# A change to a kernel

A Trainium2 kernel in raw Bass. Each change is traced through the code before it is run; then its result is given, and at the end why.

## The inputs

The reference program's inputs, by name, type and shape:

~~~text
x: float32 [16, 256, 256]
ctx_768: float32 [16, 120, 192]
mask_BxS_bf1: bool [16, 256]
mask_BxS2_bf1: bool [16, 120]
L0_xattn_Wq: float32 [256, 512]
L0_xattn_Wk: float32 [192, 512]
L0_xattn_Wv: float32 [192, 512]
L0_xattn_Wo: float32 [512, 256]
L0_xattn_bo: float32 [256]
L0_ffn_weight: float32 [256, 256]
L0_ffn_bias: float32 [256]
L1_xattn_w_q: float32 [256, 256]
L1_xattn_b_q: float32 [256]
L1_xattn_w_k: float32 [192, 256]
L1_xattn_b_k: float32 [256]
L1_xattn_w_v: float32 [192, 256]
L1_xattn_b_v: float32 [256]
L1_xattn_w_o: float32 [256, 256]
L1_xattn_b_o: float32 [256]
L1_ffn_gate_w: float32 [16, 256]
L1_ffn_expert_w: float32 [16, 256, 256]
L1_ffn_expert_b: float32 [16, 256]
L2_xattn_Wq: float32 [256, 1024]
L2_xattn_Wk: float32 [192, 1024]
L2_xattn_Wv: float32 [192, 1024]
L2_xattn_Wout: float32 [1024, 256]
L2_xattn_bout: float32 [256]
L2_ffn_ternary_weight: int32 [256, 256]
L2_ffn_bias: float32 [256]
L2_ffn_act_scale: float32 []
L3_xattn_Wq: float32 [256, 128]
L3_xattn_Wk: float32 [192, 128]
L3_xattn_Wv: float32 [192, 256]
L3_xattn_W_film_in: float32 [256, 512]
L3_xattn_b_film_in: float32 [512]
L3_xattn_W_film_out: float32 [256, 512]
L3_xattn_b_film_out: float32 [512]
L3_xattn_g_norm_in: float32 [256]
L3_xattn_b_norm_in: float32 [256]
L3_xattn_g_norm_out: float32 [256]
L3_xattn_b_norm_out: float32 [256]
L3_xattn_g_ffn: float32 [256]
L3_xattn_b_ffn: float32 [256]
L3_xattn_W1: float32 [256, 1024]
L3_xattn_b1: float32 [1024]
L3_xattn_W2: float32 [1024, 256]
L3_xattn_b2: float32 [256]
L3_xattn_log_dt: float32 [256]
L3_xattn_A_re: float32 [256, 64]
L3_xattn_A_im: float32 [256, 64]
L3_xattn_C_re: float32 [256, 64]
L3_xattn_C_im: float32 [256, 64]
L3_xattn_D_skip: float32 [256]
L3_xattn_mod_gate: float32 []
L3_ffn_Wr: float32 [8, 256]
L3_ffn_Wqkv: float32 [8, 256, 384]
L3_ffn_Wo: float32 [8, 128, 256]
~~~

## The kernel

This version passes the check below. Parts that the changes do not touch are left out, as marked.

~~~python
from contextlib import ExitStack
import numpy as np
import concourse.bass as bass
from concourse import mybir
F32 = mybir.dt.float32
BF16 = mybir.dt.bfloat16
F32R = mybir.dt.float32r
I32 = mybir.dt.int32
U32 = mybir.dt.uint32
U8 = mybir.dt.uint8
ALU = mybir.AluOpType
ACT = mybir.ActivationFunctionType
AX = mybir.AxisListType
P = 128
B, S, D = 16, 256, 256
NCTX, DC = 120, 192
LANES = S // P
TILES = B * LANES
DK = D // P
CP = DC // 2
# ... lines 21 to 24 left out
        self.sem, self.base = sem, 0
    def count(self, n):
        return self.base + n + 1
class Chain:
    def __init__(self, eng, sem):
        self.eng, self.sem, self.n = eng, sem, 0
    def restart(self):
        if self.n:
            self.eng.sem_clear(self.sem)
        self.n = 0
    def restart_always(self):
        self.eng.sem_clear(self.sem)
        self.n = 0
    def link(self, instruction):
        self.n += 1
        instruction.then_inc(self.sem, 1)
        self.eng.wait_ge(self.sem, self.n)
def program(nc, io, out, stages):
    with ExitStack() as ctx:
        whole = Whole(nc, io, ctx)
        load_x(nc, whole)
        held, held_for_one = ctx.enter_context(ExitStack()), ctx.enter_context(ExitStack())
        for lifetime, stage in stages:
# ... lines 48 to 59 left out
class Whole:
    def __init__(self, nc, io, ctx):
        self.nc, self.io = nc, io
        self.x_res = ctx.enter_context(nc.sbuf_tensor("x_res", [P, TILES + 1, D], F32))
        self.ident = ctx.enter_context(nc.sbuf_tensor("ident", [P, P], F32))
        self.ident16 = ctx.enter_context(nc.sbuf_tensor("ident16", [P, P], BF16))
        self.ones = ctx.enter_context(nc.sbuf_tensor("ones", [P, P], F32))
# ... lines 67 to 71 left out
        self.psum = ctx.enter_context(nc.psum_tensor("psum", [P, 8, 512], F32))
        self.counters = {}
        self.held = {}
        self.ctx = ctx
        self.chains = {e: ctx.enter_context(nc.semaphore(f"{e}_chain")) for e in ("dve", "pool", "act")}
    def counter(self, name):
        if name not in self.counters:
            self.counters[name] = Counter(self.ctx.enter_context(self.nc.semaphore(name)))
        return self.counters[name]
    def lane(self, s):
        return self.psum[:, 4 * s:4 * s + 4, :]
    def advance(self, **events):
        for name, n in events.items():
            self.counters[name].base += n
# ... lines 86 to 88 left out
def load_x(nc, w):
    loaded = w.counter("inputs_loaded")
    for name in LOOKED_BACK:
        w.counter(name).base = HEAD_START
    with nc.Block() as block:
        @block.sync
        def _(sp):
            for name in LOOKED_BACK:
                sp.sem_inc(w.counter(name).sem, HEAD_START)
# ... lines 98 to 102 left out
            sp.dma_start(w.ident[:, :], w.io["ident"]).then_inc(loaded.sem, 16)
            sp.wait_ge(loaded.sem, 16 * 5)
        @block.vector
        def _(dve):
            dve.memset(w.ones[:, :], 1.0)
            dve.memset(w.x_res[:, TILES, :], 0.0)
            dve.memset(w.neg_half[:, :], -0.5)
            dve.memset(w.eps[:, :], LN_EPS)
            dve.wait_ge(loaded.sem, 16 * 5)
            dve.tensor_copy(w.ident16[:, :], w.ident[:, :])
    loaded.base += 16 * 5
def store_x(nc, w, out):
    stored = w.counter("output_stored")
    with nc.Block() as block:
        @block.sync
        def _(sp):
            out_tiles = out.rearrange("b (l p) d -> p (b l) d", p=P)
            step = TILES // 4
            for c in range(4):
                sp.dma_start(out_tiles[:, c * step:(c + 1) * step, :],
                             w.x_res[:, c * step:(c + 1) * step, :]).then_inc(stored.sem, 16)
            sp.wait_ge(stored.sem, 16 * 4)
def layernorm_stats(dve, w, chain, u, s):
    chain.link(dve.bn_stats(w.stats[:, s, :], w.x_res[:, u, :]))
    dve.bn_aggr(w.mean_var[:, s, :], w.stats[:, s, :]).then_inc(w.counter("stats_ready").sem, 1)
def layernorm_rstd(pool, w, chain, u, s):
    pool.wait_ge(w.counter("stats_ready").sem, w.counter("stats_ready").count(u))
    chain.link(pool.tensor_tensor(w.rstd[:, s:s + 1], w.mean_var[:, s, 1:2], w.eps[:, 0:1], ALU.add))
    pool.tensor_tensor(w.rstd[:, s:s + 1], w.rstd[:, s:s + 1], w.neg_half[:, 0:1],
                       ALU.pow).then_inc(w.counter("rstd_ready").sem, 1)
def layernorm_apply(dve, w, xn, u, s):
    dve.wait_ge(w.counter("rstd_ready").sem, w.counter("rstd_ready").count(u))
    return dve.tensor_scalar(xn, w.x_res[:, u, :], w.mean_var[:, s, 0:1], w.rstd[:, s:s + 1],
                             ALU.subtract, ALU.mult)
def transpose_tile(pe, w, xn, bank, ident):
# ... lines 138 to 143 stand in the diff
    parts = inner // P
    per = P // pad
    scale = float(dim) ** -0.5
    def prefetch(nc, w, ctx):
        io = w.io
        def sb(name, shape, dt=F32):
            return ctx.enter_context(nc.sbuf_tensor(f"{tag}_{name}", shape, dt))
        wq = sb("wq", [P, DK, inner])
        wk = sb("wk", [CP, 2, inner])
        wv = sb("wv", [CP, 2, inner])
        wo = sb("wo", [P, parts, D])
        bo = sb("bo", [2, D])
        ctx_t = sb("ctx_t", [CP, 2, B, NCTX])
        bq = sb("bq", [P, parts])
        bk = sb("bk", [P, parts])
        bv = sb("bv", [2, inner])
        padded = pad != dim
        biased = q_b is not None
        cleared = w.counter("weights_cleared")
        loaded = w.counter(f"{tag}_weights_loaded")
        loads = []
        if padded:
            for k in range(DK):
                loads.append((wq[:, k, :].rearrange("p (h e) -> p h e", e=pad)[:, :, 0:dim],
                              io[q_w][k * P:(k + 1) * P, :].rearrange("p (h e) -> p h e", e=dim)))
            for k in range(2):
                for dst, src in ((wk, io[k_w]), (wv, io[v_w])):
                    loads.append((dst[:, k, :].rearrange("p (h e) -> p h e", e=pad)[:, :, 0:dim],
# ... lines 172 to 190 left out
        with nc.allow_non_contiguous_dma(reason="padded weights"), nc.Block() as block:
            @block.sync
            def _(sp):
                if padded:
                    sp.wait_ge(cleared.sem, cleared.count(0))
                for dst, src in loads:
                    sp.dma_start(dst, src).then_inc(loaded.sem, 16)
            @block.gpsimd
            def _(pool):
                if padded:
                    for t in (wq, wk, wv, wo):
                        pool.memset(t[:, :, :], 0.0)
                    for t in (bq, bk):
                        pool.memset(t[:, :], 0.0)
                    pool.memset(bv[:, :], 0.0).then_inc(cleared.sem, 1)
        if padded:
            cleared.base += 1
        w.held[tag] = (wq, wk, wv, wo, bo, ctx_t, bq, bk, bv, 16 * len(loads))
    def stage(nc, w, ctx):
        def sb(name, shape, dt=F32):
            return ctx.enter_context(nc.sbuf_tensor(f"{tag}_{name}", shape, dt))
        wq, wk, wv, wo, bo, ctx_t, bq, bk, bv, all_loaded = w.held[tag]
        loaded = w.counter(f"{tag}_weights_loaded")
# ... lines 214 to 218 left out
        is_low = sb("is_low", [2, 1])
        ones_r = sb("ones_r", [2, P], F32R)
        ctx_b = sb("ctx_b", [CP, 2, NCTX])
        k_t = sb("k_t", [P, parts, NCTX])
        v = sb("v", [NCTX, inner])
        xn = sb("xn", [P, LANES, D])
        xn_t = sb("xn_t", [P, DK, P])
        q_t = sb("q_t", [P, parts, P])
        top = sb("top", [P, per, parts])
        total = sb("total", [P, per, parts])
        prob = sb("prob", [P, LANES, per, parts, NCTX])
        prob_t = sb("prob_t", [NCTX, per, parts, P])
        attn_t = sb("attn_t", [P, parts, P])
        sig = w.counter
        ctx_copied, k_psum, k_ready, v_psum, v_ready = (
            sig(n) for n in ("ctx_copied", "k_psum", "k_ready", "v_psum", "v_ready"))
        xn_ready, xn_t_psum, xn_t_ready = sig("xn_ready"), sig("xn_t_psum"), sig("xn_t_ready")
        q_psum, q_ready = sig("q_psum"), sig("q_ready")
        scores_psum, shifted, exped = sig("scores_psum"), sig("shifted"), sig("exped")
        normalised, rows_split = sig("normalised"), sig("rows_split")
        prob_t_psum, prob_t_ready = sig("prob_t_psum"), sig("prob_t_ready")
        attn_psum, attn_ready = sig("attn_psum"), sig("attn_ready")
        out_psum, x_updated = sig("out_psum"), sig("x_updated")
        scores = w.psum[:, 0:per, 0:parts * NCTX].rearrange("p r (k j) -> p r k j", j=NCTX)
        softmax_is_long = per > 2
        def turns(eng, turn):
            def some(t):
                return lambda ahead: 0 <= t + ahead < TILES
# ... lines 247 to 425 left out
        w.advance(rows_split=1, **{name: TILES for name in (
            "stats_ready", "rstd_ready", "xn_ready", "xn_t_psum", "xn_t_ready", "q_psum", "q_ready",
            "scores_psum", "shifted", "exped", "normalised", "attn_psum", "attn_ready", "out_psum",
            "x_updated")})
        w.advance(prob_t_psum=TILES * per, prob_t_ready=TILES * per)
# ... lines 431 to 434 left out
        io = w.io
        def sb(name, shape, dt=F32):
            return ctx.enter_context(nc.sbuf_tensor(f"{tag}_{name}", shape, dt))
        w_t = sb("w_t", [P, DK, D], BF16)
        w_scale = sb("w_scale", [P, D])
        bias = sb("bias", [P, D])
        prepare(nc, w, sb, w_t, w_scale, bias)
        xn = sb("xn", [P, LANES, D])
# ... lines 443 to 448 left out
        sig = w.counter
        xn_ready, xn_t_psum, xn_t_ready = sig("xn_ready"), sig("xn_t_psum"), sig("xn_t_ready")
        out_psum, x_updated, x_biased = sig("out_psum"), sig("x_updated"), sig("x_biased")
        def turns(eng, turn):
            def some(t):
                return lambda ahead: 0 <= t + ahead < TILES
# ... lines 455 to 516 left out
            def _(act):
                def turn(t, s, exists):
                    if exists(1):
                        act.wait_ge(xn_t_psum.sem, xn_t_psum.count(t + 1))
                        act.activation(x_qt[:, 1 - s, :, :], w.lane(1 - s)[:, 0, 0:P].bitcast(BF16)
                                       .rearrange("p (k t) -> p k t", t=P), ACT.Copy).then_inc(xn_t_ready.sem, 1)
                turns(act, turn)
# ... lines 524 to 548 left out
    loaded, quantised, turned = w.counter("weights_loaded"), w.counter("w_quantised"), w.counter("w_turned")
    all_loaded = loaded.base + 32
    with nc.Block() as block:
        @block.sync
        def _(sp):
            sp.dma_start(weight[:, :, :], w.io["L0_ffn_weight"].rearrange("(m p) n -> p m n", p=P)
                         ).then_inc(loaded.sem, 16)
            sp.dma_start(bias[:, :], w.io["L0_ffn_bias"].partition_broadcast(P)).then_inc(loaded.sem, 16)
            sp.wait_ge(loaded.sem, all_loaded)
# ... lines 558 to 590 left out
    loaded.base = all_loaded
    w.advance(w_quantised=1, w_turned=1)
def prepare_ternary(nc, w, sb, w_t, w_scale, bias):
    weight = sb("weight", [P, DK, D], I32)
    loaded = w.counter("weights_loaded")
    all_loaded = loaded.base + 48
    with nc.Block() as block:
        @block.sync
        def _(sp):
            sp.dma_start(weight[:, :, :], w.io["ternary_t"].rearrange("(k p) n -> p k n", p=P)
                         ).then_inc(loaded.sem, 16)
            sp.dma_start(bias[:, :], w.io["L2_ffn_bias"].partition_broadcast(P)).then_inc(loaded.sem, 16)
            sp.dma_start(w_scale[:, 0:1], w.io["act_scale"].partition_broadcast(P)).then_inc(loaded.sem, 16)
            sp.wait_ge(loaded.sem, all_loaded)
        @block.vector
        def _(dve):
            chain = Chain(dve, w.chains["dve"])
            dve.wait_ge(loaded.sem, all_loaded)
            chain.link(dve.tensor_scalar(w_scale[:, 0:1], w_scale[:, 0:1], 1e-5, None, ALU.max))
            chain.link(dve.reciprocal(w_scale[:, 1:2], w_scale[:, 0:1]))
            chain.link(dve.tensor_scalar(w_t[:, :, :], weight[:, :, :], -1.0, None, ALU.add))
            chain.restart()
    loaded.base = all_loaded
EXPERTS = 16
# ... lines 615 to 617 left out
def place_experts(nc, w, ctx):
    w.held["experts"] = ctx.enter_context(nc.sbuf_tensor("moe_we", [P, DK, EXPERTS, D], F32))
# ... lines 620 to 623 left out
        def _(sp):
            for c in range(CUTS):
                for k in range(DK):
                    sp.dma_start(we[:, k, c * EC:(c + 1) * EC, :],
                                 w.io["expert_t"][k * P:(k + 1) * P, c * EC:(c + 1) * EC, :]
                                 ).then_inc(w.counter(f"cut{c}_loaded").sem, 16)
def experts_stage(nc, w, ctx):
    io = w.io
    def sb(name, shape, dt=F32):
        return ctx.enter_context(nc.sbuf_tensor(f"moe_{name}", shape, dt))
# ... lines 634 to 640 left out
    ones_r = sb("ones_r", [P, P], F32R)
    is_low = sb("is_low", [2, 1])
    iota = sb("iota", [P, EXPERTS])
    xn = sb("xn", [P, LANES, D])
    xn_t = sb("xn_t", [P, LANES, DK, P])
    xn_high = sb("xn_high", [P, LANES, DK, P], F32R)
    xn_low = sb("xn_low", [P, LANES, DK, P], F32R)
    top = sb("top", [P, LANES])
    e = sb("e", [P, LANES, EXPERTS])
    total = sb("total", [P, LANES])
# ... lines 651 to 657 left out
    sig = w.counter
    loaded = sig("weights_loaded")
# ... lines 660 to 663 left out
    xn_ready, xn_t_psum, xn_t_ready = sig("xn_ready"), sig("xn_t_psum"), sig("xn_t_ready")
    parts_ready = sig("xn_parts_ready")
    gate_psum, shifted, exped = sig("scores_psum"), sig("shifted"), sig("exped")
# ... lines 667 to 671 left out
        def _(sp):
            sp.dma_start(gate[:, :, :], io["gate_t"].rearrange("(k p) e -> p k e", p=P)).then_inc(loaded.sem, 16)
            sp.dma_start(iota[:, :], io["iota"][0:EXPERTS].partition_broadcast(P)).then_inc(loaded.sem, 16)
            for row in range(2):
                sp.dma_start(be[row:row + 1, :, :], io["L1_ffn_expert_b"].rearrange("(a e) n -> a e n", a=1)
                             ).then_inc(loaded.sem, 16)
# ... lines 678 to 831 left out
    loaded.base = few_loaded
# ... lines 833 to 835 left out
    w.advance(expert_psum=TILES * PAIRS, gated_ready=TILES * PAIRS, gated_used=TILES * PAIRS,
              we_high_ready=CUTS, we_low_ready=CUTS, expert_bias_ready=1, expert_bias_cleared=1)
def global_attention_stage(nc, w, ctx):
    heads, dim = 8, 128
    scale = 1.5 * float(dim) ** -0.5
    chunk = 4 * NCTX
    chunks = B // 4
    KEYS = B * NCTX
    KT = KEYS // P
    QT = 4
    QW = QT * P
# ... lines 847 to 851 left out
    io = w.io
    def sb(name, shape, dt=F32):
        return ctx.enter_context(nc.sbuf_tensor(f"global_{name}", shape, dt))
    ctx_t = sb("ctx_t", [CP, 2, KEYS])
    xn = sb("xn", [P, LANES, D])
    xn_t = sb("xn_t", [P, DK, TILES * P])
    bout = sb("bout", [P, D])
    wk = sb("wk", [CP, 2, dim])
    wv = sb("wv", [CP, 2, dim])
    wq = sb("wq", [P, DK, dim])
    wo = sb("wo", [P, D])
# ... lines 863 to 865 left out
    prob = sb("prob", [P, 2, QT, KEYS])
    part_sum = sb("part_sum", [P, 2, QT, chunks])
    inverse = sb("inverse", [P, 2, QT])
    top = sb("top", [P, chunks])
    bias = sb("bias", [P, 2])
    prob_t_high, prob_t_low = (sb(n, [P, RING, QW], F32R) for n in ("prob_t_high", "prob_t_low"))
    attn_t = sb("attn_t", [P, QW])
    sig = w.counter
    loaded, bout_loaded = sig("weights_loaded"), sig("bout_loaded")
    kv_loaded, wq_loaded, wo_loaded = sig("kv_weights_loaded"), sig("wq_loaded"), sig("wo_loaded")
    xn_ready, xn_t_psum, xn_t_ready = sig("xn_ready"), sig("xn_t_psum"), sig("xn_t_ready")
    k_psum, k_high_ready, k_ready = sig("k_psum"), sig("k_high_ready"), sig("k_ready")
    v_psum, v_high_ready, v_ready = sig("v_psum"), sig("v_high_ready"), sig("v_ready")
    q_psum, q_high_ready, q_ready = sig("q_psum"), sig("q_high_ready"), sig("q_ready")
    scores_psum, bias_ready, exped = sig("scores_psum"), sig("shifted"), sig("exped")
    prob_t_psum, high_ready, low_ready = sig("prob_t_psum"), sig("prob_t_high_ready"), sig("prob_t_low_ready")
    attn_psum, attn_ready = sig("attn_psum"), sig("attn_ready")
    out_psum, x_updated = sig("out_psum"), sig("x_updated")
    def over_tiles(eng, turn):
        def some(t):
            return lambda ahead: 0 <= t + ahead < TILES
# ... lines 887 to 895 left out
        def _(sp):
            sp.dma_start(bout[:, :], io["L2_xattn_bout"].partition_broadcast(P)).then_inc(bout_loaded.sem, 16)
            sp.dma_start(ctx_t[:, :, :], io["ctx_t"].rearrange("(k p) b j -> p k (b j)", p=CP)
                         ).then_inc(loaded.sem, 16)
# ... lines 900 to 928 left out
        def _(act):
            def turn(t, s, exists):
                if exists(1):
                    act.wait_ge(xn_t_psum.sem, xn_t_psum.count(t + 1))
                    act.activation(xn_t[:, :, bass.ds((t + 1) * P, P)], w.lane(1 - s)[:, 0, 0:D]
                                   .rearrange("p (k t) -> p k t", t=P), ACT.Copy).then_inc(xn_t_ready.sem, 1)
            over_tiles(act, turn)
        @block.tensor
        def _(pe):
            def turn(t, s, exists):
                if exists(1):
                    if exists(-1):
                        pe.wait_ge(xn_t_ready.sem, xn_t_ready.count(t - 1))
                    pe.wait_ge(xn_ready.sem, xn_ready.count(t + 1))
                    transpose_tile(pe, w, xn[:, 1 - s, :], w.lane(1 - s)[:, 0, :],
                                   w.ident[:, :]).then_inc(xn_t_psum.sem, 1)
            over_tiles(pe, turn)
# ... lines 946 to 1149 left out
            def turn(n, par, k):
                for j in range(QT):
                    last = pe.transpose(w.psum[:, 4 + k % 2, j * P:(j + 1) * P],
                                        prob[:, par, j, k * P:(k + 1) * P], w.ident[:, :])
                last.then_inc(prob_t_psum.sem, 1)
# ... lines 1155 to 1245 left out
    w.advance(shifted=heads * TILES, scores_psum=heads * TILES * chunks, exped=heads * TILES * chunks)
    w.advance(**{name: heads * QUADS * KT for name in ("prob_t_psum", "prob_t_high_ready", "prob_t_low_ready")})
    w.advance(out_psum=heads * QUADS * 2, x_updated=heads * QUADS * 2)
# ... lines 1249 to 1255 left out
def spectral_kernel(nc, w, ctx):
    io = w.io
# ... lines 1258 to 1260 left out
    sig = w.counter
    loaded, gathered = sig("weights_loaded"), sig("lags_gathered")
# ... lines 1263 to 1265 left out
    with ExitStack() as once, nc.Block() as block:
        def sb(name, shape):
            return once.enter_context(nc.sbuf_tensor(f"ssm_{name}", shape, F32))
# ... lines 1269 to 1271 left out
        r, turn, tan, cos, sin, half = (sb(n, [P, D]) for n in ("r", "turn", "tan", "cos", "sin", "half"))
# ... lines 1273 to 1281 left out
        all_loaded = loaded.base + 16 * n_loads
# ... lines 1283 to 1406 left out
    loaded.base = all_loaded
    gathered.base += 16 * GROUP * B_PARTS
    w.advance(ssm_dve=5, ssm_act=10, states_made=1, lag_psum=1, lag_copied=B_PARTS, spectra_psum=1)
    return by_cos, by_sin, by_last
def selective_stage(nc, w, ctx):
    heads, dim, top_k = 4, 32, 32
# ... lines 1413 to 1415 left out
    scale = float(dim) ** -0.5
    io = w.io
    by_cos, by_sin, by_last = spectral_kernel(nc, w, ctx)
    def sb(name, shape, dt=F32):
        return ctx.enter_context(nc.sbuf_tensor(f"sel_{name}", shape, dt))
    wq = sb("wq", [P, DK, heads * dim])
    wk = sb("wk", [CP, 2, heads * dim])
    wv = sb("wv", [CP, 2, D])
# ... lines 1424 to 1427 left out
    is_low = sb("is_low", [2, 1])
    ones_r = sb("ones_r", [2, P], F32R)
    rows = {n: sb(n, [P, D]) for n in ("g_norm_in", "b_norm_in", "g_ffn", "b_ffn", "g_norm_out", "b_norm_out",
                                       "b2", "D_skip")}
# ... lines 1432 to 1441 left out
    ctx_t = sb("ctx_t", [CP, 2, B, NCTX])
    ctx_b = sb("ctx_b", [CP, 2, NCTX])
    k_t = sb("k_t", [P, NCTX])
    v = sb("v", [NCTX, D])
    xl_t = sb("xl_t", [P, DK, LANES, P])
    q_t = sb("q_t", [P, LANES, P])
    score = sb("score", [P, heads, LANES, NCTX])
    rest = sb("rest", [P, heads, LANES, NCTX])
    top = sb("top", [P, heads, LANES])
    best = sb("best", [P, heads, LANES, 8])
    total = sb("total", [P, heads, LANES])
# ... lines 1453 to 1469 left out
    sig = w.counter
    loaded = sig("weights_loaded")
# ... lines 1472 to 1490 left out
    all_loaded = loaded.base + 16 * len(loads)
# ... lines 1492 to 1518 left out
        _, mean_var, r = norms[half]
# ... lines 1520 to 1522 left out
    with nc.allow_non_contiguous_dma(reason="biases by partition"), nc.Block() as block:
        @block.sync
        def _(sp):
            for dst, src in loads:
                sp.dma_start(dst, src).then_inc(loaded.sem, 16)
            for dst, src in late_loads:
                sp.dma_start(dst, src).then_inc(late_loaded.sem, 16)
# ... lines 1530 to 1537 left out
                    pool.tensor_copy(ctx_b[:, :, :], ctx_t[:, :, i, :]).then_inc(c_["ctx_copied"].sem, 1)
# ... lines 1539 to 1626 left out
                        "p (l t) -> p l t", t=P)).then_inc(c_["q_ready"].sem, 1)
# ... lines 1628 to 1858 left out
def chosen_attention_stage(nc, w, ctx):
    experts, slots, hp, rotate = 8, 32, 128, 64
    scale = float(hp) ** -0.5
    HALF = experts // 2
    GROUPS = 2
    io = w.io
    N = B * slots
    def sb(name, shape, dt=F32):
        return ctx.enter_context(nc.sbuf_tensor(f"cho_{name}", shape, dt))
# ... lines 1868 to 1903 left out
        def _(sp):
            sp.dma_start(wr[:, :, :], io["wr_t"].rearrange("(k p) e -> p k e", p=P)).then_inc(wr_loaded.sem, 16)
            for dst, src in loads:
                sp.dma_start(dst, src).then_inc(loaded.sem, 16)
# ... lines 1908 to 2008 left out
        def _(pool):
            def turn(i, par, has_next):
                pool.wait_ge(gather_psum.sem, gather_psum.count(i - 2))
                pool.tensor_copy(xn_b[:, par, :, :], xn_all[:, bass.ds(i * LANES, LANES), :]
                                 ).then_inc(xn_kept.sem, 1)
            over_pairs(pool, turn)
# ... lines 2015 to 2033 left out
        def _(act):
            def turn(i, par, has_next):
                act.wait_ge(gather_psum.sem, gather_psum.count(i))
                for c in range(2):
                    act.activation(rope[:, c, :, i, :], w.psum[:, 4 * par + 2 + c, 0:D]
                                   .rearrange("p (e j) -> p e j", j=slots), ACT.Copy).then_inc(rope_kept.sem, 1)
            over_pairs(act, turn)
# ... lines 2041 to 2114 left out
    attn_psum, attn_ready, put_psum, put_ready = (sig(n) for n in ("attn_psum", "attn_ready", "put_psum",
                                                                  "put_ready"))
    hot_t_psum, hot_t_ready, out_psum, x_updated = (sig(n) for n in ("hot_t_psum", "hot_t_ready", "out_psum",
# ... lines 2118 to 2123 left out
    with nc.Block() as block:
# ... lines 2125 to 2136 left out
        def _(dve):
            chain = Chain(dve, w.chains["dve"])
            def turn(i, now, nxt):
# ... lines 2140 to 2144 left out
                if nxt:
# ... lines 2146 to 2150 left out
                    dve.tensor_tensor(masked[:, :, :], masked[:, :, :],
                                      top[:, :].unsqueeze(2).to_broadcast(in_group),
                                      ALU.subtract).then_inc(shifted.sem, 1)
# ... lines 2154 to 2162 left out
                    dve.wait_ge(exped.sem, exped.count(i + 1))
# ... lines 2164 to 2167 left out
                if now:
                    dve.wait_ge(out_psum.sem, out_psum.count(i))
                    tiles = w.x_res[:, bass.ds(i * LANES, LANES), :]
                    dve.tensor_tensor(tiles, tiles, w.psum[:, 5, :].rearrange("p (l d) -> p l d", d=D),
                                      ALU.add).then_inc(x_updated.sem, 1)
# ... lines 2173 to 2175 left out
        def _(act):
            def turn(i, now, nxt):
                if now:
                    act.wait_ge(hot_t_psum.sem, hot_t_psum.count(i))
                    act.activation(hot_t[:, :, :], w.psum[:, 2, :].rearrange("p (g s) -> p g s", g=GROUPS),
                                   ACT.Copy).then_inc(hot_t_ready.sem, 1)
                    act.wait_ge(attn_psum.sem, attn_psum.count(i))
                    act.activation(attn[:, :, :], w.psum[:, 3, 0:GROUPS * P].rearrange("p (g t) -> p g t", t=P),
                                   ACT.Copy).then_inc(attn_ready.sem, 1)
                if nxt:
                    act.wait_ge(shifted.sem, shifted.count(i + 1))
# ... lines 2187 to 2189 left out
                    last.then_inc(exped.sem, 1)
                if now:
                    act.wait_ge(put_psum.sem, put_psum.count(i))
                    act.activation(put[:, :, :], w.psum[:, 4, :].rearrange("p (g d) -> p g d", d=D),
                                   ACT.Copy).then_inc(put_ready.sem, 1)
            over_batches(act, turn)
        @block.tensor
        def _(pe):
            def turn(i, now, nxt):
                groups = [(g, slice(g * HALF, (g + 1) * HALF)) for g in range(GROUPS)]
                if now:
# ... lines 2201 to 2206 left out
                    last.then_inc(prob_t_psum.sem, 1)
# ... lines 2208 to 2213 left out
                if nxt:
                    pe.wait_ge(q_staged.sem, q_staged.count(i + 1))
                    for g, es in groups:
                        last = pe.matmul(w.psum[:, 0, g * P:(g + 1) * P], q_b[:, es, :],
                                         gathered[:, 1, es, i + 1, :], start=True, stop=True)
                    last.then_inc(scores_psum.sem, 1)
                if now:
                    pe.wait_ge(prob_t_ready.sem, prob_t_ready.count(i))
                    for g, _ in groups:
# ... lines 2223 to 2225 left out
                    pe.wait_ge(attn_ready.sem, attn_ready.count(i))
                    for g, _ in groups:
                        for x in range(HALF):
                            rows = slice(x * slots, (x + 1) * slots)
                            last = pe.matmul(w.psum[rows, 4, g * D:(g + 1) * D], attn[:, g, rows],
                                             wo[:, g * HALF + x, :], start=True, stop=True)
                    last.then_inc(put_psum.sem, 1)
                    pe.wait_ge(put_ready.sem, put_ready.count(i))
                    pe.wait_ge(hot_t_ready.sem, hot_t_ready.count(i))
                    pe.wait_ge(x_updated.sem, x_updated.count(i - 1))
                    for s in range(LANES):
                        for g, _ in groups:
                            last = pe.matmul(w.psum[:, 5, s * D:(s + 1) * D], hot_t[:, g, s * P:(s + 1) * P],
                                             put[:, g, :], start=(g == 0), stop=(g == GROUPS - 1))
                    last.then_inc(out_psum.sem, 1)
            over_batches(pe, turn)
    w.advance(**{name: B for name in (
        "q_staged", "v_staged", "scores_psum", "shifted", "exped", "normalised", "prob_t_psum", "prob_t_ready",
        "attn_psum", "attn_ready", "put_psum", "put_ready", "hot_ready", "hot_t_psum", "hot_t_ready", "out_psum",
# ... lines 2245 to 2253 stand in the diff
STAGES = [
    ("compute", first_stage),
    ("hold", place_experts),
    ("hold for one stage", load_self1),
    ("compute", quantised_stage("int8", prepare_int8)),
    ("hold", load_experts),
    ("last of one stage", self1),
    ("last of all", experts_stage),
    ("compute", global_attention_stage),
    ("compute", quantised_stage("ternary", prepare_ternary)),
    ("compute", selective_stage),
    ("compute", chosen_attention_stage),
]
def shape_tables():
    turn = 2.0 * np.pi / FREQ
# ... lines 2269 to 2335 left out
~~~

## The check

Each version is built for the chip and then run in the instruction-level simulator with its race detector on. The run must end, and the outputs must be finite and agree with the reference within bounds. A version can fail by a data race, a semaphore race, a deadlock, NaN or inf, wrong values, a read of memory that it has not written, or a refusal by the build. The simulator fills memory that was never written with NaN and refuses most reads of bytes that still belong to an earlier tile.

## Change 1, to the kernel above

~~~diff
--- before.py
+++ after.py
@@ -138,6 +138,323 @@
     for k in range(DK):
         last = pe.transpose(bank[:, k * P:(k + 1) * P], xn[:, k * P:(k + 1) * P], ident)
     return last
+def narrow_heads_stage(tag, q_w, k_w, v_w, o_w, o_b, q_b, k_b, v_b):
+    heads, dim = 16, 16
+    inner = heads * dim
+    parts = inner // P
+    groups = 4
+    rows = P // groups
+    pair = rows // dim
+    cols = parts * pair
+    scale = float(dim) ** -0.5
+    def prefetch(nc, w, ctx):
+        io = w.io
+        def sb(name, shape, dt=F32):
+            return ctx.enter_context(nc.sbuf_tensor(f"{tag}_{name}", shape, dt))
+        wq = sb("wq", [P, DK, inner])
+        wk = sb("wk", [CP, 2, inner])
+        wv = sb("wv", [CP, 2, inner])
+        wo = sb("wo", [P, parts, D])
+        rows_2 = sb("bias_rows", [2, 2, D])
+        ctx_t = sb("ctx_t", [CP, 2, B, NCTX])
+        bq = sb("bq", [P, parts])
+        bk = sb("bk", [P, parts])
+        loaded = w.counter(f"{tag}_weights_loaded")
+        with nc.allow_non_contiguous_dma(reason="biases by partition"), nc.Block() as block:
+            @block.sync
+            def _(sp):
+                sp.dma_start(wq[:, :, :], io[q_w].rearrange("(k p) n -> p k n", p=P)).then_inc(loaded.sem, 16)
+                sp.dma_start(wk[:, :, :], io[k_w].rearrange("(k p) n -> p k n", p=CP)).then_inc(loaded.sem, 16)
+                sp.dma_start(wv[:, :, :], io[v_w].rearrange("(k p) n -> p k n", p=CP)).then_inc(loaded.sem, 16)
+                sp.dma_start(wo[:, :, :], io[o_w].rearrange("(k p) n -> p k n", p=P)).then_inc(loaded.sem, 16)
+                sp.dma_start(rows_2[:, 0, :], io[o_b].partition_broadcast(2)).then_inc(loaded.sem, 16)
+                sp.dma_start(rows_2[:, 1, :], io[v_b].partition_broadcast(2)).then_inc(loaded.sem, 16)
+                sp.dma_start(bq[:, :], io[q_b].rearrange("(k p) -> p k", p=P)).then_inc(loaded.sem, 16)
+                sp.dma_start(bk[:, :], io[k_b].rearrange("(k p) -> p k", p=P)).then_inc(loaded.sem, 16)
+                sp.dma_start(ctx_t[:, :, :, :],
+                             io["ctx_t"].rearrange("(k p) b j -> p k b j", p=CP)).then_inc(loaded.sem, 16)
+        w.held[tag] = (wq, wk, wv, wo, rows_2, ctx_t, bq, bk, 16 * 9)
+    def stage(nc, w, ctx):
+        def sb(name, shape, dt=F32):
+            return ctx.enter_context(nc.sbuf_tensor(f"{tag}_{name}", shape, dt))
+        wq, wk, wv, wo, rows_2, ctx_t, bq, bk, all_loaded = w.held[tag]
+        loaded = w.counter(f"{tag}_weights_loaded")
+        rows_high = sb("rows_high", [2, 2, D], F32R)
+        row_parts = sb("row_parts", [P, 2, D], F32R)
+        is_low = sb("is_low", [2, 1])
+        ones_r = sb("ones_r", [P, P], F32R)
+        mask = sb("mask", [P, pair])
+        bk_masked = sb("bk_masked", [P, parts, pair])
+        is_col = sb("is_col", [P, cols])
+        less_col = sb("less_col", [P, cols, NCTX], F32R)
+        ctx_b = sb("ctx_b", [CP, 2, NCTX])
+        k_t = sb("k_t", [P, parts, pair, NCTX])
+        v = sb("v", [NCTX, pair, inner])
+        xn = sb("xn", [P, LANES, D])
+        xn_t = sb("xn_t", [P, DK, P])
+        q_t = sb("q_t", [P, parts, P])
+        top = sb("top", [P, groups, rows])
+        top_t = sb("top_t", [P, P], F32R)
+        total = sb("total", [P, heads])
+        share = sb("share", [P, heads, dim])
+        prob = sb("prob", [P, LANES, parts, groups, pair, NCTX])
+        prob_t = sb("prob_t", [NCTX, groups, cols, P])
+        attn_raw = sb("attn_raw", [P, parts, P])
+        attn_t = sb("attn_t", [P, parts, P])
+        sig = w.counter
+        ctx_copied, k_psum, k_ready, v_psum, v_ready = (
+            sig(n) for n in ("ctx_copied", "k_psum", "k_ready", "v_psum", "v_ready"))
+        xn_ready, xn_t_psum, xn_t_ready = sig("xn_ready"), sig("xn_t_psum"), sig("xn_t_ready")
+        q_psum, q_ready = sig("q_psum"), sig("q_ready")
+        scores_psum, shifted, exped = sig("scores_psum"), sig("shifted"), sig("exped")
+        top_ready, top_t_psum, top_t_ready = sig("top_ready"), sig("top_t_psum"), sig("top_t_ready")
+        share_ready, share_psum = sig("share_ready"), sig("share_psum")
+        tables_ready, v_cleared = sig("tables_ready"), sig("v_cleared")
+        prob_t_psum, prob_t_ready = sig("prob_t_psum"), sig("prob_t_ready")
+        attn_kept, attn_ready = sig("attn_kept"), sig("attn_ready")
+        out_psum, x_updated = sig("out_psum"), sig("x_updated")
+        scores = w.psum[:, 0:groups, 0:cols * NCTX].rearrange("p r (k j) -> p r k j", j=NCTX)
+        prob_t_banks = (4, 5, 6, 4)
+        q_cols = w.psum[:, 4, 0:inner]
+        xn_t_cols, kv_cols = w.psum[:, 5, 0:D], w.psum[:, 5, D:2 * D]
+        top_t_cols, out_cols = w.psum[:, 6, 0:P], w.psum[:, 6, D:2 * D]
+        attn_cols, share_cols = w.psum[:, 7, 0:inner], w.psum[:, 7, inner:2 * inner]
+        def turns(eng, turn):
+            def some(t):
+                return lambda ahead: 0 <= t + ahead < TILES
+            for t in range(-4, 0):
+                turn(t, t % LANES, t // LANES, some(t))
+            with eng.Fori(0, B - 2) as i:
+                for s in range(LANES):
+                    turn(i * LANES + s, s, i, lambda ahead: True)
+            for t in range(TILES - 4, TILES):
+                turn(t, t % LANES, t // LANES, some(t))
+        with nc.Block() as block:
+            @block.gpsimd
+            def _(pool):
+                chain = Chain(pool, w.chains["pool"])
+                pool.memset(v[:, :, :], 0.0).then_inc(v_cleared.sem, 1)
+                pool.wait_ge(loaded.sem, all_loaded)
+                def turn(t, s, batch, exists):
+                    if s == 0:
+                        chain.restart_always()
+                    if s == 1 and exists(3):
+                        if exists(1):
+                            pool.wait_ge(v_psum.sem, v_psum.count(batch + 1))
+                        pool.tensor_copy(ctx_b[:, :, :], ctx_t[:, :, batch + 2, :]).then_inc(ctx_copied.sem, 1)
+                    if exists(4):
+                        layernorm_rstd(pool, w, chain, t + 4, s)
+                turns(pool, turn)
+                chain.restart_always()
+            @block.vector
+            def _(dve):
+                chain = Chain(dve, w.chains["dve"])
+                dve.wait_ge(loaded.sem, all_loaded)
+                dve.tensor_scalar(is_low[:, :], w.ident[0:2, 1:2], -1.0, None, ALU.mult)
+                dve.memset(row_parts[:, :, :].bitcast(F32), 0.0)
+                dve.memset(top[:, :, :], 0.0)
+                dve.tensor_copy(ones_r[:, :], w.ones[:, :])
+                chain.link(dve.tensor_copy(rows_high[:, :, :], rows_2[:, :, :]))
+                dve.scalar_tensor_tensor(row_parts[0:2, :, :], rows_high[:, :, :].bitcast(F32), is_low[:, :],
+                                         rows_2[:, :, :], ALU.mult, ALU.add)
+                dve.tensor_reduce(mask[:, :], w.ident[:, :].rearrange("p (r a e) -> p a r e", a=pair, e=dim),
+                                  AX.XY, ALU.max)
+                chain.link(dve.tensor_reduce(is_col[:, :], w.ident[:, :].rearrange("p (r k) -> p k r", k=rows)
+                                             [:, 0:cols, :], AX.X, ALU.max))
+                dve.tensor_tensor(bk_masked[:, :, :], bk[:, :].unsqueeze(2).to_broadcast([P, parts, pair]),
+                                  mask[:, :].unsqueeze(1).to_broadcast([P, parts, pair]), ALU.mult)
+                chain.link(dve.tensor_scalar(less_col[:, :, :],
+                                             is_col[:, :].unsqueeze(2).to_broadcast([P, cols, NCTX]), -1.0, None,
+                                             ALU.mult))
+                dve.engine_nop().then_inc(tables_ready.sem, 1)
+                def turn(t, s, batch, exists):
+                    if s == 0:
+                        chain.restart_always()
+                    if exists(2):
+                        dve.wait_ge(scores_psum.sem, scores_psum.count(t + 2))
+                        dve.tensor_reduce(top[:, :, 0:cols], scores, AX.X, ALU.max).then_inc(top_ready.sem, 1)
+                    if exists(1):
+                        dve.wait_ge(exped.sem, exped.count(t + 1))
+                        chain.link(dve.tensor_reduce(total[:, :], prob[:, 1 - s, :, :, :, :]
+                                                     .rearrange("p m r a j -> p (m r a) j"), AX.X, ALU.add))
+                        chain.link(dve.reciprocal(total[:, :], total[:, :]))
+                        dve.tensor_copy(share[:, :, :], total[:, :].unsqueeze(2)
+                                        .to_broadcast([P, heads, dim])).then_inc(share_ready.sem, 1)
+                    if exists(4):
+                        layernorm_stats(dve, w, chain, t + 4, s)
+                    if exists(0):
+                        dve.wait_ge(out_psum.sem, out_psum.count(t))
+                        dve.tensor_tensor(w.x_res[:, t, :], out_cols, w.x_res[:, t, :],
+                                          ALU.add).then_inc(x_updated.sem, 1)
+                    if exists(4):
+                        layernorm_apply(dve, w, xn[:, s, :], t + 4, s).then_inc(xn_ready.sem, 1)
+                    if exists(1):
+                        dve.wait_ge(attn_kept.sem, attn_kept.count(t + 1))
+                        dve.tensor_tensor(attn_t[:, :, :], attn_raw[:, :, :],
+                                          share_cols.rearrange("p (k t) -> p k t", t=P),
+                                          ALU.mult).then_inc(attn_ready.sem, 1)
+                turns(dve, turn)
+                chain.restart_always()
+            @block.scalar
+            def _(act):
+                act.wait_ge(tables_ready.sem, tables_ready.count(0))
+                act.wait_ge(v_cleared.sem, v_cleared.count(0))
+                def keep_prob_t(u, r):
+                    act.wait_ge(prob_t_psum.sem, prob_t_psum.count(u * groups + r))
+                    act.activation(prob_t[:, r, :, :], w.psum[0:NCTX, prob_t_banks[r], 0:cols * P]
+                                   .rearrange("p (k t) -> p k t", t=P), ACT.Copy).then_inc(prob_t_ready.sem, 1)
+                def turn(t, s, batch, exists):
+                    if exists(1):
+                        for r in range(3):
+                            keep_prob_t(t + 1, r)
+                    if exists(2):
+                        act.wait_ge(top_t_psum.sem, top_t_psum.count(t + 2))
+                        act.activation(top_t[:, :], top_t_cols, ACT.Copy).then_inc(top_t_ready.sem, 1)
+                    if exists(1):
+                        keep_prob_t(t + 1, 3)
+                    if exists(3):
+                        act.wait_ge(xn_t_psum.sem, xn_t_psum.count(t + 3))
+                        act.activation(xn_t[:, :, :], xn_t_cols.rearrange("p (k t) -> p k t", t=P),
+                                       ACT.Copy).then_inc(xn_t_ready.sem, 1)
+                    if exists(2):
+                        act.wait_ge(shifted.sem, shifted.count(t + 2))
+                        act.activation(prob[:, s, :, :, :, :].rearrange("p m r a j -> p r m (a j)"),
+                                       w.psum[:, 0:groups, 0:cols * NCTX].rearrange("p r (m c) -> p r m c", m=parts),
+                                       ACT.Exp, scale=scale).then_inc(exped.sem, 1)
+                    if exists(3):
+                        act.wait_ge(q_psum.sem, q_psum.count(t + 3))
+                        for m in range(parts):
+                            last = act.activation(q_t[:, m, :], q_cols[:, m * P:(m + 1) * P], ACT.Identity,
+                                                  bias=bq[:, m:m + 1])
+                        last.then_inc(q_ready.sem, 1)
+                    if exists(1):
+                        act.wait_ge(share_psum.sem, share_psum.count(t + 1))
+                        act.activation(attn_raw[:, :, :], attn_cols.rearrange("p (k t) -> p k t", t=P),
+                                       ACT.Copy).then_inc(attn_kept.sem, 1)
+                    if s == 1 and exists(3):
+                        act.wait_ge(k_psum.sem, k_psum.count(batch + 2))
+                        for m in range(parts):
+                            for a in range(pair):
+                                last = act.activation(k_t[:, m, a, :], kv_cols[:, m * NCTX:(m + 1) * NCTX],
+                                                      ACT.Identity, bias=bk_masked[:, m, a:a + 1],
+                                                      scale=mask[:, a:a + 1])
+                        last.then_inc(k_ready.sem, 1)
+                    if s == 0 and exists(2):
+                        act.wait_ge(v_psum.sem, v_psum.count(batch + 1))
+                        for a in range(pair):
+                            last = act.activation(
+                                v[:, a, :].rearrange("j (g a e) -> j g a e", a=pair, e=dim)[:, :, a, :],
+                                kv_cols[0:NCTX, :].rearrange("j (g a e) -> j g a e", a=pair, e=dim)[:, :, a, :],
+                                ACT.Copy)
+                        last.then_inc(v_ready.sem, 1)
+                turns(act, turn)
+            @block.tensor
+            def _(pe):
+                pe.wait_ge(loaded.sem, all_loaded)
+                pe.wait_ge(tables_ready.sem, tables_ready.count(0))
+                def turn(t, s, batch, exists):
+                    if exists(2):
+                        if s == 0:
+                            pe.wait_ge(k_ready.sem, k_ready.count(batch + 1))
+                        pe.wait_ge(q_ready.sem, q_ready.count(t + 2))
+                        if exists(1):
+                            pe.wait_ge(exped.sem, exped.count(t + 1))
+                        for m in range(parts):
+                            for r in range(groups):
+                                here = slice(r * rows, (r + 1) * rows)
+                                last = pe.matmul(w.psum[:, r, m * pair * NCTX:(m + 1) * pair * NCTX],
+                                                 q_t[here, m, :], k_t[here, m, :, :], start=True, stop=True)
+                        last.then_inc(scores_psum.sem, 1)
+                    if exists(1):
+                        pe.wait_ge(exped.sem, exped.count(t + 1))
+                        if s == 1:
+                            pe.wait_ge(v_ready.sem, v_ready.count(batch + 1))
+                        for r in range(groups):
+                            if r == 2 and exists(-1):
+                                pe.wait_ge(x_updated.sem, x_updated.count(t - 1))
+                            if r == 3:
+                                pe.wait_ge(prob_t_ready.sem, prob_t_ready.count((t + 1) * groups))
+                            for k in range(cols):
+                                last = pe.transpose(w.psum[0:NCTX, prob_t_banks[r], k * P:(k + 1) * P],
+                                                    prob[:, 1 - s, k // pair, r, k % pair, :], w.ident[:, :])
+                            last.then_inc(prob_t_psum.sem, 1)
+                    if s == 1 and exists(3):
+                        pe.wait_ge(ctx_copied.sem, ctx_copied.count(batch + 2))
+                        if exists(1):
+                            pe.wait_ge(prob_t_ready.sem, prob_t_ready.count((t + 1) * groups + 1))
+                        for m in range(parts):
+                            for k in range(2):
+                                last = pe.matmul(kv_cols[:, m * NCTX:(m + 1) * NCTX], wk[:, k, m * P:(m + 1) * P],
+                                                 ctx_b[:, k, :], start=(k == 0), stop=(k == 1))
+                        last.then_inc(k_psum.sem, 1)
+                    if s == 0 and exists(2):
+                        if exists(1):
+                            pe.wait_ge(prob_t_ready.sem, prob_t_ready.count((t + 1) * groups + 1))
+                        pe.matmul(kv_cols[0:NCTX, :], ones_r[:, 0:NCTX], row_parts[:, 1, :], start=True, stop=False)
+                        for k in range(2):
+                            last = pe.matmul(kv_cols[0:NCTX, :], ctx_b[:, k, :], wv[:, k, :], start=False,
+                                             stop=(k == 1))
+                        last.then_inc(v_psum.sem, 1)
+                    if exists(2):
+                        pe.wait_ge(top_ready.sem, top_ready.count(t + 2))
+                        if exists(1):
+                            pe.wait_ge(prob_t_ready.sem, prob_t_ready.count((t + 1) * groups + 2))
+                        pe.transpose(top_t_cols, top[:, :, :], w.ident[:, :]).then_inc(top_t_psum.sem, 1)
+                    if exists(3):
+                        pe.wait_ge(xn_ready.sem, xn_ready.count(t + 3))
+                        transpose_tile(pe, w, xn[:, 1 - s, :], xn_t_cols, w.ident[:, :]).then_inc(xn_t_psum.sem, 1)
+                    if exists(2):
+                        pe.wait_ge(top_t_ready.sem, top_t_ready.count(t + 2))
+                        for r in range(groups):
+                            here = slice(r * rows, (r + 1) * rows)
+                            pe.matmul(w.psum[:, r, 0:cols * NCTX], top_t[here, :], less_col[here, :, :],
+                                      start=True, stop=False)
+                        for m in range(parts):
+                            for r in range(groups):
+                                here = slice(r * rows, (r + 1) * rows)
+                                last = pe.matmul(w.psum[:, r, m * pair * NCTX:(m + 1) * pair * NCTX],
+                                                 q_t[here, m, :], k_t[here, m, :, :], start=False,
+                                                 stop=(m == parts - 1))
+                        last.then_inc(shifted.sem, 1)
+                    if exists(0):
+                        pe.wait_ge(attn_ready.sem, attn_ready.count(t))
+                        if exists(1):
+                            pe.wait_ge(prob_t_ready.sem, prob_t_ready.count((t + 1) * groups + 2))
+                        pe.matmul(out_cols, ones_r[:, :], row_parts[:, 0, :], start=True, stop=False)
+                        for k in range(parts):
+                            last = pe.matmul(out_cols, attn_t[:, k, :], wo[:, k, :], start=False,
+                                             stop=(k == parts - 1))
+                        last.then_inc(out_psum.sem, 1)
+                    if exists(3):
+                        pe.wait_ge(xn_t_ready.sem, xn_t_ready.count(t + 3))
+                        for m in range(parts):
+                            for k in range(DK):
+                                last = pe.matmul(q_cols[:, m * P:(m + 1) * P], wq[:, k, m * P:(m + 1) * P],
+                                                 xn_t[:, k, :], start=(k == 0), stop=(k == DK - 1))
+                        last.then_inc(q_psum.sem, 1)
+                    if exists(1):
+                        pe.wait_ge(prob_t_ready.sem, prob_t_ready.count((t + 1) * groups + 3))
+                        for m in range(parts):
+                            for a in range(pair):
+                                for r in range(groups):
+                                    here = slice(r * rows, (r + 1) * rows)
+                                    first = m * P + r * rows
+                                    last = pe.matmul(attn_cols[here, m * P:(m + 1) * P], v[:, a, first:first + rows],
+                                                     prob_t[:, r, m * pair + a, :], start=(a == 0),
+                                                     stop=(a == pair - 1))
+                        pe.wait_ge(share_ready.sem, share_ready.count(t + 1))
+                        for m in range(parts):
+                            last = pe.transpose(share_cols[:, m * P:(m + 1) * P],
+                                                share[:, m * heads // parts:(m + 1) * heads // parts, :], w.ident[:, :])
+                        last.then_inc(share_psum.sem, 1)
+                turns(pe, turn)
+        w.advance(**{name: B for name in ("ctx_copied", "k_psum", "k_ready", "v_psum", "v_ready")})
+        w.advance(tables_ready=1, v_cleared=1, **{name: TILES for name in (
+            "stats_ready", "rstd_ready", "xn_ready", "xn_t_psum", "xn_t_ready", "q_psum", "q_ready",
+            "scores_psum", "top_ready", "top_t_psum", "top_t_ready", "shifted", "exped", "share_ready",
+            "share_psum", "attn_kept", "attn_ready", "out_psum", "x_updated")})
+        w.advance(prob_t_psum=TILES * groups, prob_t_ready=TILES * groups)
+    return prefetch, stage
 def attention_stage(tag, heads, dim, q_w, k_w, v_w, o_w, o_b, q_b=None, k_b=None, v_b=None):
     pad = max(dim, 32)
     inner = heads * pad
@@ -2245,9 +2562,9 @@
         "x_updated")})
 load_self0, self0 = attention_stage("self0", 8, 64, "L0_xattn_Wq", "L0_xattn_Wk", "L0_xattn_Wv", "L0_xattn_Wo",
                                     "L0_xattn_bo")
-load_self1, self1 = attention_stage("self1", 16, 16, "L1_xattn_w_q", "L1_xattn_w_k", "L1_xattn_w_v",
-                                    "L1_xattn_w_o", "L1_xattn_b_o", "L1_xattn_b_q", "L1_xattn_b_k",
-                                    "L1_xattn_b_v")
+load_self1, self1 = narrow_heads_stage("self1", "L1_xattn_w_q", "L1_xattn_w_k", "L1_xattn_w_v",
+                                       "L1_xattn_w_o", "L1_xattn_b_o", "L1_xattn_b_q", "L1_xattn_b_k",
+                                       "L1_xattn_b_v")
 def first_stage(nc, w, ctx):
     load_self0(nc, w, ctx)
     self0(nc, w, ctx)
~~~

### Trace

1. Hunks in order.
 - Hunk 1 adds `narrow_heads_stage`. Its `prefetch` makes 9 DMAs on `self1_weights_loaded` and no zero padding. Its `stage` has new SBUF tiles, banks 0-3 for scores, bank 4 for `q_cols` and prob_t r=0,3, bank 5 for prob_t r=1, `xn_t_cols` and `kv_cols`, bank 6 for prob_t r=2, `top_t_cols` and `out_cols`, and bank 7 for attn and share. New counters: `top_ready`, `top_t_psum`, `top_t_ready`, `share_ready`, `share_psum`, `tables_ready`, `v_cleared`, `attn_kept`.
 - Hunk 2 builds self1 from it.

2. Space. The held tiles are about 25.6 KB per partition. The old ones with inner 512 had four 4096-byte weights, 15360 of context, 1024 and 2048 of rows: about 34.8 KB. Stage tiles are led by `prob` 2·2·4·2·120·4 = 15360 and `prob_t` 8192, about 43 KB in all, against about 36 KB of printed old ones. The sum does not grow.

3. Loop trips. `turns` gives t=-4..-1, then 0..27, then 28..31. `exists(4)` covers tiles 0..31 over t=-4..27. K for batch 0 is made at t=-3 (s=1, batch=-2) and for batch 15 at t=27: 16 events. V runs from t=-2 to t=28: 16 events. prob_t has 32·4 = 128. All agree with `w.advance`. At t=0 in the loop `exists(-1)` is true, but `x_updated.count(-1)` is the base itself and passes at once. `rows_split` and `normalised` are neither incremented nor advanced here, which is consistent.

4. Tables. `mask[p,a]` is 1 where (p%32)//16 == a; `is_col[p,k]` is 1 where p%32 == k. `is_low` is [0,-1], so `row_parts` row 0 is the rounded bias, row 1 the remainder, the rest 0 from the memset. `chain.link` on `rows_high` and on `is_col` stands before their readers, and also comes later than `is_low` and `mask` on the one in-order queue. `less_col` is linked before `engine_nop` raises `tables_ready`, so ACT and PE see complete tables. `loaded` reaches ACT through DVE.

5. Values. Head order is m·8+r·2+a. `k_t` is K·mask + bias·mask, so a 32-row product isolates one head. `top_t[here].T @ less_col[here]` gives minus the head's maximum over 480 columns; columns 4..31 of `top` were zeroed. Rounding of the maximum in F32R cancels, since `total` sums the same exponentials. V keeps only its own a-columns per a, and two a-terms accumulate into 32 output rows. `share` repeats 1/total 16 times per head, and its transpose matches attn's feature rows.

6. Written bits. In the second scores pass the less_col matmul starts the bank, then all QK pieces have `start=False`, so both halves add. In attn, m=1 with a=0 clears quadrant r of bank 7, but m=0 was already finished at a=1; data stays. In K, m=1's start follows m=0's stop. As the Trainium skill's PSUM page states, a start clears bits and leaves data, so none loses a sum. Row tile r writes only bank r, so different row tiles do not share a bank.

7. Does q overwrite bank 4 while ACT reads prob_t r=3? PE waits only `xn_t_ready.count(t + 3)` before q. ACT issues `keep_prob_t(t + 1, 3)` ahead of the xn_t copy, and the PSUM page states ScalarE is strict FIFO; the later increment covers the earlier read. For r=0 next turn, `q_ready` is waited in the scores step; r=3 of this turn waits r=0's `prob_t_ready`.

8. Does xn_t, a write in bank 5, meet ACT's read of `kv_cols`? ACT waits `xn_t_psum` and copies xn_t before it reaches the K or V copy, so the PE transposes are finished. The next write is r=1 of the next turn: after K it follows `k_ready.count(batch + 1)` with the new batch; after V it follows `v_ready` at s=1. At t=28 V of batch 15, then t=29 waits v_ready(15). K or V itself waits r=1's `prob_t_ready`.

9. Bank 6: r=2 waits `x_updated.count(t - 1)`; top_t waits r=2's copy; out comes after `top_t_ready`, or r=2's copy. At t=31 no wait on x_updated(30) is written. `attn_ready(31)` is DVE's last instruction of turn 30, after that turn's x_res add, so it covers the read.

10. Bank 7: PE waits `attn_ready.count(t)` before out(t), hence before attn(t+1). ACT reads attn after `share_psum`; DVE reads share after `attn_kept`. No two engines meet.

11. Banks 0-3: scores wait `exped(t+1)`; the second pass waits `top_t_ready`, which follows DVE's `top_ready`; Exp waits `shifted`.

12. SBUF reuse.
 - `prob[:, s]` for t+2: PE transposes of tile t precede `shifted`, and DVE's total of tile t precedes `top_ready(t+2)`.
 - `v`: ACT overwrites at s=0 after `share_psum(t+1)`, which follows attn's reads.
 - `k_t`: ACT has waited `shifted(t+2)`.
 - `ctx_b`: Pool waits `v_psum.count(batch + 1)`.
 - `share` and `top`: DVE has passed `attn_kept(t+1)`, behind both PE reads.
 - `attn_t`: DVE waited `out_psum(t)`.
 - `xn[:, s]`: `scores_psum(t+2)` follows the old transpose.
 - `attn_raw`: `share_psum(t+1)` follows `attn_ready(t)`.
 - `prob_t`: the next `prob_t_psum` follows attn on PE.

13. Deadlock? At turn t DVE waits scores (t+2), exped (t+1), out_psum(t), rstd(t+4), attn_kept(t+1). PE before out needs top_ready(t+2), already issued, xn_ready(t+3) and attn_ready(t), from turn t-1. ACT's r=3 copy comes after top_t, while PE's own `prob_t_ready` waits need only r=0..2 until attn. PE's attn wait for r=3 and `share_ready` comes after all that feeds them. Turns -4 to -1 run the same order with parts absent. No cycle.

14. Semaphores: each new counter has one incrementing engine. `restart_always` clears after every link was waited on the same engine, including at t=-4.

15. Legality. A [P,1] scale on ACT is allowed per the Trainium skill's ScalarE page. 3-D operands with 2-D outputs occur already in `pe.matmul(w.psum[:, 0, ...], q_b[:, es, :], ...)`; the transposes of `top` and `share` are contiguous 128-column views. The memset through `.bitcast(F32)` of `row_parts` under an F32R read depends on a builder check that the Trainium skill does not describe; zeros need no rounding. Matmul and transpose outputs in PSUM stay inside one bank (480, 512 columns).

16. Weighing. No fault was found in order, values, bits or space. The riskiest access is q into bank 4 against ACT's prob_t r=3 read; `pe.wait_ge(xn_t_ready.sem, xn_t_ready.count(t + 3))` closes it through ACT's order. The residual doubt is builder rules on F32R and 3-D transposes. The forecast is a pass.

Verdict before the run: it passes the check (chance of passing: 77 in 100).

### Result

The version passed the check. It also gave the right result on a Trainium2 chip.

## Why change 1 passed

A near version failed with a data race:

~~~text
PsumBankConflict: PSUM bank conflict (core 0): Activation READ(psum) and the earlier PE WRITE(psum) both use PSUM bank 6, partitions 0-31, and nothing orders them: the earlier instruction is PE instruction #3679 and engine Activation is only synchronized with PE instructions through #3674.
Prior Instruction I-2210 :  PE Matmult wait:S[attn_ready]>=67 out=[dt.float32@psum_set+3328:[[4096, 128], [1, 256]]] in=[dt.float32r@self1_row_parts_set:[[512, 128], [1, 256]], dt.float32r@self1_ones_r_set:[[128, 128], [1, 128]]] start_tensor_calc=True stop_tensor_calc=False tile_size=(128, 128) tile_position=(0, 0) 
[cut]
~~~

From that version to this one:

~~~diff
--- before.py
+++ after.py
@@ -419,4 +419,6 @@
                     if exists(0):
                         pe.wait_ge(attn_ready.sem, attn_ready.count(t))
+                        if exists(1):
+                            pe.wait_ge(prob_t_ready.sem, prob_t_ready.count((t + 1) * groups + 2))
                         pe.matmul(out_cols, ones_r[:, :], row_parts[:, 0, :], start=True, stop=False)
                         for k in range(parts):
~~~

One place that can break is bank 6, which holds prob_t r=2, `top_t_cols` and `out_cols`. In the code, ACT must finish `keep_prob_t(t + 1, 2)` before PE starts `out_cols`.

While `exists(2)` is true, PE's wait on `top_t_ready.count(t + 2)` covers this, because ACT copies r=2 before it copies `top_t_cols`. At t=30 `exists(2)` is false and `exists(1)` still true, so that wait is gone. `attn_ready.count(30)` belongs to the previous turn and says nothing of r=2 for tile 31. Only `prob_t_ready.count((t + 1) * groups + 2)` then orders the pair. At t=31 there is no r=2.

The near version lacks exactly that wait. Its message prints PE writing at `psum_set+3328`, which is 6·512+256, the start of `out_cols`, from `row_parts` and `ones_r`, waiting only on `attn_ready`. ACT was synchronized only through #3674, before #3679. The ACT instruction is cut; it is likely the r=2 copy at t=30, by elimination.

The deciding rule, that two engines may not use one bank and quadrant unordered, is in the message and on the Trainium skill's PSUM page, which says the hardware does not arbitrate.

The trace in hindsight. The forecast was right. Step 9 decided it: "out comes after `top_t_ready`, or r=2's copy" names both orders, and the second is the one the near version lacked. Step 16 put the greatest risk at bank 4; the near run shows bank 6 failing once its wait is absent, while bank 4 without its wait is not run. The pass settles step 15's doubts on the F32R memset through `.bitcast(F32)` and on the 3-D transposes for the build; the chip run, reported separately, gave the right result.

To carry over. When a pipelined loop shares a PSUM bank among several uses, check the draining turns, where a stage guarded by `exists(2)` drops out and takes with it a wait that had been ordering another engine's read before the next write.
